# A change to a kernel

A Trainium2 kernel in raw Bass. Each change is traced through the code before it is run; then its result is given, and at the end why.

## The inputs

From the reference program:

~~~python
kernel_name = 'mk_gnn_preln_d2_gnn_r8_3f8e70'
~~~

The reference program's inputs, by name, type and shape:

~~~text
x: float32 [12500, 64]
src: int32 [212500]
dst: int32 [212500]
edge_attr_64: float32 [212500, 64]
L0_gnn_Wl: float32 [3, 64, 64]
L0_gnn_Wr: float32 [3, 64, 64]
L0_gnn_b: float32 [3, 64]
L1_gnn_W0: float32 [128, 64]
L1_gnn_b0: float32 [64]
L1_gnn_W1: float32 [64, 64]
L1_gnn_b1: float32 [64]
L1_gnn_W2: float32 [64, 64]
L1_gnn_b2: float32 [64]
~~~

## The kernel

This version passes the check below. Parts that the changes do not touch are left out, as marked.

~~~python
from contextlib import ExitStack
import concourse.bass as bass
from concourse import mybir
F32 = mybir.dt.float32
F16 = mybir.dt.float16
BF16 = mybir.dt.bfloat16
F8 = mybir.dt.float8e4
F8E5 = mybir.dt.float8e5
I32 = mybir.dt.int32
U8 = mybir.dt.uint8
U16 = mybir.dt.uint16
ALU = mybir.AluOpType
ACT = mybir.ActivationFunctionType
AX = mybir.AxisListType
N = 12500
E = 212500
D = 64
LAYERS = 3
EPS = 1e-5
GP = 125
GT = N // GP
GE = E // GP
P = 128
LO = 125
HI = N // LO
G = 5
NB = 26
DB = 375
BLOCK = DB + LO
SUBS = BLOCK // LO
SKEW = 3
DENSE = NB * DB
TILES_D = DENSE // LO
TILES_S = HI - TILES_D
NG = N // G
NT = NG // LO
DG = DB // G
HI2 = HI // 2
HALF = HI2 * G
COLS = HALF + G
NO_COL = 510
WORDS = HI2 * DB
TRI = 3
QUAD = 4
UNITS = DG // TRI
PER_GROUP = 5
BATCHES = UNITS // PER_GROUP
W = TRI * PER_GROUP
C_WORDS = 63
L_WORDS = 32
ONE_E5 = 0x3C
BYTE_STEP = 0x20
PS_SLOTS = 2
ROW = 425
ROWS = E // ROW
ROW_SLOTS = 13
HEADS = 4
EQ_SLOTS = 3
HT_SLOTS = 6
PARTS = ((0, 8), (8, 12), (12, 16))
COUNT_MAX = 15.5
A_SCALE = 512.0
LOW_SCALE = 2048.0
MAX_H = 60000.0
CHUNKS = 5
CHUNK = HI // CHUNKS
CHUNK_WORDS = WORDS // CHUNKS
SR = 17
NS = E // (LO * SR)
SPAN = 152
S_WORDS = SPAN // 4
SE_WORDS = N + SPAN
GC = TILES_S + 1
FIRST_S = NS - GC
SP_FIRST = DENSE - 2 * LO
# ... lines 76 to 81 stand in the diff
assert HEADS * LO * ROW == E and NO_COL % G == 0 and NT * LO * G == N and PARTS[-1][1] * LO >= NB * DG
assert LO * SR * NS == E and TILES_S == NB - 1 - SKEW and ROW * ROWS == E
def dense_path(nc, x, src, dst, attr, Wl, Wr, b, W0, b0, W1, b1, W2, b2, out, verdict, used, kept):
    with ExitStack() as ctx:
        def sb(name, shape, dt=F32, stack=ctx):
            return stack.enter_context(nc.sbuf_tensor(name, shape, dt))
        def pb(name, shape, dt=F32, stack=ctx):
            return stack.enter_context(nc.psum_tensor(name, shape, dt))
        def sem(name, stack=ctx):
            used.append(stack.enter_context(nc.semaphore(name)))
            return used[-1]
        def pool_dma_sem(name):
            return kept.enter_context(nc.semaphore(name))
        matrix = nc.dram_tensor("matrix", (NB, P, WORDS), U16).ap()
        h_T = [nc.dram_tensor(f"h_T{i}", (D, NB * BLOCK), F32).ap() for i in range(LAYERS)]
        rcnt_d = nc.dram_tensor("rcnt_d", (1, NB * BLOCK), F32).ap()
        rcnt_n = nc.dram_tensor("rcnt_n", (1, N), F32).ap()
        h_tab = [nc.dram_tensor(f"h_tab{i}", (N, 2 * D), F16).ap() for i in range(LAYERS)]
        H_all = [sb(f"H{i}", [P, HI, 2 * D], F16) for i in range(2)]
        H = [h[0:LO, :, :] for h in H_all]
        low = sb("low", [P, NG], F16)
        col = sb("col", [P, NG], F16)
        rel_word = sb("rel_word", [LO, NS * SR], U16)
        rel_value = sb("rel_value", [LO, NS * SR], BF16)
        base_i = sb("base_i", [1, NS], I32)
        base_sp = sb("base_sp", [1, GC], I32)
        gidx = sb("gidx", [P, GC * SR], I32)
        ident = sb("ident", [P, P])
        wl = sb("wl", [P, LAYERS, D])
        wr = sb("wr", [D + 1, LAYERS, D])
        w0a = sb("w0a", [P, D])
        w0v = sb("w0v", [D, D])
        w1 = sb("w1", [D, D])
        w2 = sb("w2", [D, D])
        b01 = sb("b01", [D, 2])
        b2_bc = sb("b2_bc", [LO, D])
        flags = sb("flags", [P, 4])
        ps_build = [pb(f"ps_build{i}", [P, 2, 512]) for i in range(PS_SLOTS)]
        ps_S = [pb(f"ps_S{i}", [P, 512]) for i in range(2)]
        ps_mix = pb("ps_mix", [P, 512])
        ps_turn = pb("ps_turn", [P, 512])
        constants = sem("constants")
        sp_turns, act_turns, pe_turns, pool_turns = sem("sp_turns"), sem("act_turns"), sem("pe_turns"), sem("pool_turns")
        def by_tile(a):
            return a.rearrange("(h p) d -> p h d", p=LO)
        with ExitStack() as part:
            def psb(name, shape, dt=F32):
                return sb("p_" + name, shape, dt, part)
            X = psb("X", [LO, HI, D])
            Y = psb("Y", [LO, HI, D])
            stat = psb("stat", [LO, 3, HI])
            heads_i = psb("heads_i", [LO, HEADS], I32)
            heads_f = psb("heads_f", [LO, HEADS])
            lim_all = psb("lim", [P, NG], U16)
            lim = lim_all[0:LO, :]
            ones = psb("ones", [1, P])
            ones_h = psb("ones_h", [P, 1], BF16)
            limit_i = psb("limit_i", [LO, NT], I32)
            limit = psb("limit", [LO, NT])
            turn_i = psb("turn_i", [1, 2, NB], I32)
            turn = psb("turn", [1, 2, NB])
            row_f = psb("row_f", [LO, NT])
            row_i = psb("row_i", [LO, NT], I32)
            begin_f = psb("begin_f", [LO, NT])
            begin_i = psb("begin_i", [LO, NT], I32)
            rows_all = psb("rows", [P, ROW_SLOTS, ROW], I32)
            rows = rows_all[0:LO, :, :]
            below = psb("below", [LO, 512])
            work = psb("work", [P, 3, NT, P])
# ... lines 151 to 337 left out
            def _(dve):
# ... lines 339 to 368 left out
                nc.vector.tensor_tensor(Y[:, :, :], X[:, :, :], m.unsqueeze(2).broadcast_to((LO, HI, D)),
# ... lines 370 to 377 left out
                nc.vector.tensor_tensor(Y[:, :, :], Y[:, :, :], v.unsqueeze(2).broadcast_to((LO, HI, D)), ALU.mult).then_inc(normed, 1)
# ... lines 379 to 433 left out
                    nc.vector.scalar_tensor_tensor(hi_f[:, at, :], hi_f[:, at, :], float(G), ok[:, at, :], ALU.mult, ALU.add).then_inc(c_ok, 1)
                source(0, *PARTS[0])
                dve.wait_ge(off_copied, len(fours(0, NT)))
                for f in range(G):
                    if f == EQ_SLOTS:
                        source(1, *PARTS[1])
                    if f >= EQ_SLOTS:
                        dve.wait_ge(counted_ok, f - EQ_SLOTS + 1)
                    nc.vector.tensor_scalar(equal[:, f % EQ_SLOTS, :], off_T, float(f), None, ALU.is_equal).then_inc(equal_ok, 1)
                dve.wait_ge(counted_ok, G)
                step(nc.vector.tensor_reduce(flags[0:LO, 0:1], ps_cnt, AX.X, ALU.add))
                step(nc.vector.tensor_scalar(cnt[:, :, :].rearrange("p t f -> p f t"), ps_cnt.rearrange("p (f t) -> p f t", f=G), 1.0, None, ALU.max))
                nc.vector.reciprocal(cnt[:, :, :], cnt[:, :, :]).then_inc(cnt_ok, 1)
                for k in range(2, len(PARTS)):
                    source(k, *PARTS[k])
        A0 = sb("A0", [P, WORDS + DB + 1], U16)
        A1S = sb("A1S", [P, SE_WORDS])
        A1 = A1S[:, :].bitcast(U16)
        def counts(a, q):
            row = a[0:LO, (q // 2) * DB:(q // 2 + 1) * DB].bitcast(F8)
            return row.rearrange("p (w b) -> p w b", b=2)[:, :, q % 2]
        def tile_of(q):
            return q // 2 + HI2 * (q % 2)
        rcb = sb("rcb", [P, BLOCK])
        hT_in = sb("hT_in", [D + 1, BLOCK])
        h_rows = sb("h_rows", [LO, SUBS, D])
        scaled = sb("scaled", [P, BLOCK])
        hT_out = hT_in[0:D, :]
        halves = sb("halves", [LO, SUBS, 2 * D], F16)
        big = sb("big", [LO, SUBS, D])
        top = sb("top", [LO, 2])
        S_sp = sb("S_sp", [P, SP_COLS])
        ramp_s = sb("ramp_s", [LO, SR, S_WORDS], U16)
        here_s = sb("here_s", [LO, SR, S_WORDS], U16)
        onehot_s = sb("onehot_s", [P, 3, SR, S_WORDS], I32)
        chunk_in = [[sem(f"chunk_in{l}_{c}") for c in range(CHUNKS)] for l in range(1, LAYERS)]
        def load_chunk(sp, l, t, c):
            at = slice(c * CHUNK_WORDS, (c + 1) * CHUNK_WORDS)
            sp.dma_start(A0[:, at], matrix[bass.ds(t, 1), :, at].rearrange("o p c -> (o p) c")).then_inc(chunk_in[l - 1][c], 16)
        def hold(eng, turns, sem_, value, *more):
            eng.wait_ge(sem_, value)
            for s_, v_ in more:
                eng.wait_ge(s_, v_)
            eng.sem_inc(turns, 1)
        def fixed(i):
            return isinstance(i, int)
        def has_sparse(j):
            return SKEW <= j < NB - 1 if fixed(j) else True
        def subs(j):
            return SUBS if has_sparse(j) else SUBS - 1
        def dense_rows(a, j):
            return a[bass.ds(j * DB, DB), :].rearrange("(k p) d -> p k d", p=LO)
        def sparse_rows(a, j):
            return a[bass.ds((j - SKEW) * LO + DENSE, LO), :]
        class Node:
            def __init__(self, layer, stack):
                def s(name):
                    return sem(f"{name}{layer}", stack)
                self.summed, self.scaled = s("summed"), s("scaled")
                self.in_, self.hT_in, self.mixed = s("node_in"), s("hT_in"), s("mixed")
                self.gath = [pool_dma_sem(f"gath{layer}_{i}") for i in range(2)]
                self.ghot, self.ghere, self.gsummed, self.gadded, self.gzero = (
                    s("ghot"), s("ghere"), s("gsummed"), s("gadded"), s("gzero"))
                if layer < LAYERS - 1:
                    self.acted, self.turned, self.high, self.resid, self.low, self.placed = (
                        s("acted"), s("turned"), s("high"), s("resid"), s("low"), s("placed"))
                    self.step, self.copied, self.stored, self.rows_d, self.rows_s = (
                        s("node_step"), s("copied"), s("stored"), s("rows_d"), s("rows_s"))
        def gather_pool(pool, nd, l, G2):
            nc.gpsimd.memset(S_sp[:, :], 0.0).then_inc(nd.gzero, 1)
            for g in range(GC):
# ... lines 505 to 510 stand in the diff
            pool.wait_ge(nd.gath[0], 16 * SR * ((GC + 1) // 2))
            pool.wait_ge(nd.gath[1], 16 * SR * (GC // 2))
        def gather_dve_hot(dve, nd, u, *free):
            at = bass.ds((u + (FIRST_S - 1)) * SR, SR)
            for s_, v_ in free:
                dve.wait_ge(s_, v_)
            if not (fixed(u) and u == 1):
                dve.wait_ge(nd.ghot, u - 1)
            nc.vector.tensor_tensor(here_s[:, :, :], ramp_s[:, :, :], rel_word[:, at].unsqueeze(2).broadcast_to((LO, SR, S_WORDS)),
                                    ALU.is_equal).then_inc(nd.ghere, 1)
            if not (fixed(u) and u == 1):
                dve.wait_ge(nd.gsummed, u - 1)
            dve.wait_ge(nd.ghere, u)
            nc.vector.tensor_tensor(onehot_s[0:LO, 2, :, :], here_s[:, :, :],
                                    rel_value[:, at].unsqueeze(2).broadcast_to((LO, SR, S_WORDS)), ALU.mult).then_inc(nd.ghot, 1)
        def gather_pe_sum(pe, nd, u, m, par, G2, to):
            slot = 1 - par
            more = [(nd.gath[slot], (m + par) * (16 * SR))]
            if not (fixed(u) and u == 1):
                more.append((nd.gadded, u - 1))
            hold(pe, pe_turns, nd.ghot, u, *more)
            for r in range(SR):
                last = nc.tensor.matmul(to, G2[slot][0:LO, 2 * D * r:2 * D * (r + 1)], onehot_s[0:LO, 2, r, :].bitcast(F8E5),
                                        start=r == 0, stop=r == SR - 1)
            last.then_inc(nd.gsummed, 1)
        def gather_dve_add(dve, nd, u, of):
            base = dve.value_load(base_sp[0:1, bass.ds(u - 1, 1)], min_val=0, max_val=SP_COLS - SPAN)
            at = S_sp[:, bass.ds(base, SPAN)]
            dve.wait_ge(nd.gsummed, u)
            if fixed(u) and u == 1:
                dve.wait_ge(nd.gzero, 1)
            nc.vector.tensor_tensor(at, at, of, ALU.add).then_inc(nd.gadded, 1)
            dve.wait_ge(nd.gadded, u)
        def node_pe_mix(pe, nd, l, j):
            hold(pe, pe_turns, nd.scaled, j + 1, (nd.hT_in, 16 * j + 16))
            for k in range(subs(j)):
                to, at = ps_mix[0:LO, D * k:D * (k + 1)], slice(LO * k, LO * (k + 1))
                nc.tensor.matmul(to, scaled[:, at], wl[:, l, :], start=True, stop=False)
                last = nc.tensor.matmul(to, hT_in[:, at], wr[:, l, :], start=False, stop=True)
            last.then_inc(nd.mixed, 1)
        def node_pe_turn(pe, nd, j):
            hold(pe, pe_turns, nd.acted, j + 1)
            for k in range(subs(j)):
                last = nc.tensor.transpose(ps_turn[0:D, LO * k:LO * (k + 1)], h_rows[:, k, :], ident[0:LO, 0:LO])
            last.then_inc(nd.turned, 1)
        def node_dve_scale(dve, nd, j, bank):
            dve.wait_ge(nd.in_, 16 * j + 16)
            dve.wait_ge(nd.summed, j + 1)
            dense = nc.vector.tensor_tensor(scaled[:, 0:DB], ps_S[bank][:, 0:DB], rcb[:, 0:DB], ALU.mult)
            if has_sparse(j):
                nc.vector.scalar_tensor_tensor(scaled[:, DB:BLOCK], S_sp[:, bass.ds((j - SKEW) * LO + (DENSE - SP_FIRST), LO)], 1.0 / A_SCALE,
                                               rcb[:, DB:BLOCK], ALU.mult, ALU.mult).then_inc(nd.scaled, 1)
            else:
                dense.then_inc(nd.scaled, 1)
        def node_act_relu(act, nd, j):
            n = subs(j)
            mixed = ps_mix[0:LO, 0:n * D].rearrange("p (k d) -> p k d", d=D)
            act.wait_ge(nd.mixed, j + 1)
            if not (fixed(j) and j == 0):
                act.wait_ge(nd.placed, j)
                act.wait_ge(nd.rows_d, j * 16)
            if not (fixed(j) and j <= SKEW):
                act.wait_ge(nd.rows_s, (j - SKEW) * 16)
            nc.scalar.activation(halves[:, 0:n, 0:D], mixed, ACT.Relu).then_inc(nd.high, 1)
            nc.scalar.activation(h_rows[:, 0:n, :], mixed, ACT.Relu).then_inc(nd.acted, 1)
# ... lines 576 to 622 left out
        with ExitStack() as part:
# ... lines 624 to 631 left out
            G2 = [of_tail(SR * 2 * D) for i in range(2)]
# ... lines 633 to 637 left out
            half_of = spare[:, 10 * DG:11 * DG].bitcast(F32)
            word_of = sb("word_of", [P, 2, DG], U16, part)
            rowmax = sb("rowmax", [P, NB], F32, part)
            def bs(name):
                return sem("b_" + name, part)
            ramp_ok, onehots, built, rows_ok = bs("ramp_ok"), bs("onehots"), bs("built"), bs("rows_ok")
            act_evacuated, dve_evacuated = bs("act_evacuated"), bs("dve_evacuated")
            code_step, here_step = bs("code_step"), bs("here_step")
            a_stored = [bs("a_stored0"), bs("a_stored1")]
            nd = Node(0, part)
            A = [A0[:, :], A1]
            windows = [p_[:, :, :].rearrange("p b (w c) -> p (b w) c", c=256)[:, 0:TRI, 0:COLS] for p_ in ps_build]
            countrow = [a[:, WORDS:WORDS + DB] for a in A]
            gsum = ps_mix[:, SUBS * D:SUBS * D + SPAN]
            block = part.enter_context(nc.Block())
            def turns(eng, body):
                for i in range(6):
                    body(i // 2, i % 2)
                with eng.Fori(3, NB // 2 - 1) as m:
                    body(m, 0)
                    body(m, 1)
                for i in range(NB - 2, NB + 2):
                    body(i // 2, i % 2)
            def does(i, lag):
                return 0 <= i - lag < NB if fixed(i) else True
            def has_chunk(i):
                return 1 <= i <= GC if fixed(i) else True
            def by_dve(k):
                return k % PER_GROUP == PER_GROUP - 1
            def evacuated_by(i, k):
                if by_dve(k):
                    return dve_evacuated, i * BATCHES + k // PER_GROUP + 1
                return act_evacuated, i * (UNITS - BATCHES) + k - k // PER_GROUP + 1
            def words_of(par, k):
                return A[par][:, 0:WORDS + DB].rearrange("p (h g f) -> p g h f", h=HI2 + 1, f=G)[:, TRI * k:TRI * (k + 1), :, :]
            def counted(par, k):
                return windows[(par + k) % PS_SLOTS].rearrange("p g (h f) -> p g h f", f=G)
            @block.sync
            def _(sp):
                def body(m, par):
                    i = m * 2 + par
                    if does(i, 1):
                        hold(sp, sp_turns, act_evacuated, i * (UNITS - BATCHES))
                        hold(sp, sp_turns, dve_evacuated, i * BATCHES)
                        for c in range(CHUNKS):
                            at = slice(c * CHUNK_WORDS, (c + 1) * CHUNK_WORDS)
                            sp.dma_start(matrix[bass.ds(i - 1, 1), :, at].rearrange("o p c -> (o p) c"),
                                         A[1 - par][:, at]).then_inc(a_stored[1 - par], 16)
                        node_sp_load(sp, nd, 0, i - 1)
                    if does(i, 2):
                        node_sp_rows(sp, nd, 0, i - 2)
                        node_sp_store(sp, nd, 0, i - 2)
                    if does(i, 1):
                        node_sp_load_turned(sp, nd, 0, i - 1)
                    if fixed(i) and i == NB:
                        sp.wait_ge(a_stored[0], 16 * CHUNKS * (NB // 2))
                        sp.wait_ge(nd.summed, NB - 1)
                        for c in range(CHUNKS):
                            load_chunk(sp, 1, 0, c)
                turns(sp, body)
                sp.wait_ge(a_stored[1], 16 * CHUNKS * (NB // 2))
                node_sp_all_stored(sp, nd)
            @block.gpsimd
            def _(pool):
                nc.gpsimd.iota(ramp[:, :, :], pattern=[[0, W], [1, C_WORDS]], base=0, channel_multiplier=0).then_inc(ramp_ok, 1)
                nc.gpsimd.iota(ramp_s[:, :, :], pattern=[[0, SR], [1, S_WORDS]], base=0, channel_multiplier=0).then_inc(ramp_ok, 1)
                nc.gpsimd.memset(onehot_c[:, :, :, C_WORDS:C_WORDS + 1], ONE_E5).then_inc(ramp_ok, 1)
                nc.gpsimd.memset(base[:, 1, :], ONE_E5).then_inc(ramp_ok, 1)
                gather_pool(pool, nd, 0, G2)
                for s_ in prep_sems:
                    pool.sem_clear(s_)
            @block.tensor
            def _(pe):
                pe.wait_ge(ramp_ok, 5)
                def body(m, par):
                    i = m * 2 + par
                    for k in range(UNITS):
                        if does(i, 0):
                            batch = k // PER_GROUP
                            slot = (par + batch) % 2
                            if k % PER_GROUP == 0:
                                hold(pe, pe_turns, onehots, i * BATCHES + batch + 1)
                            if k >= PS_SLOTS:
                                hold(pe, pe_turns, *evacuated_by(i, k - PS_SLOTS))
                            elif not (fixed(i) and i == 0):
                                hold(pe, pe_turns, *evacuated_by(i - 1, k + UNITS - PS_SLOTS))
                            for g in range(TRI):
                                w = k % PER_GROUP * TRI + g
                                last = nc.tensor.matmul(windows[(par + k) % PS_SLOTS][:, g, :], onehot_l[:, slot, w, :].bitcast(F8E5),
                                                        onehot_c[:, slot, w, :].bitcast(F8E5)[:, 0:COLS], start=True, stop=True)
                            last.then_inc(built, 1)
                        if does(i, 1):
                            if k == 0:
                                more = [(nd.scaled, i - 2)] if not (fixed(i) and i < 3) else []
                                hold(pe, pe_turns, act_evacuated, i * (UNITS - BATCHES), (dve_evacuated, i * BATCHES), *more)
                            for q in range(QUAD * k, QUAD * k + QUAD):
                                last = nc.tensor.matmul(ps_S[1 - par][:, 0:DB], H[0][:, tile_of(q), :], counts(A[1 - par], q),
                                                        start=q == 0, stop=q == HI - 1)
                                if q == HI - 1:
                                    last.then_inc(nd.summed, 1)
                        if does(i, 2) and k == 4:
                            node_pe_mix(pe, nd, 0, i - 2)
                        if does(i, 2) and k == 9:
                            node_pe_turn(pe, nd, i - 2)
                        if has_chunk(i) and k == 20:
                            gather_pe_sum(pe, nd, i, m, par, G2, gsum)
                turns(pe, body)
            @block.scalar
            def _(act):
                def body(m, par):
                    i = m * 2 + par
                    for k in range(UNITS):
                        if does(i, 0) and not by_dve(k):
                            more = []
                            if k == 0 and not (fixed(i) and i < 2):
                                more = [(nd.summed, i - 1)]
                                more.append((rows_ok, i - 1))
                                more.append((a_stored[par], (i - par) * (8 * CHUNKS)))
                            hold(act, act_turns, built, i * UNITS + k + 1, *more)
                            nc.scalar.activation(words_of(par, k), counted(par, k), ACT.Copy).then_inc(act_evacuated, 1)
                        if does(i, 2) and k == 5:
                            node_act_relu(act, nd, i - 2)
                        if does(i, 2) and k == 11:
                            node_act_low(act, nd, i - 2)
                            node_act_turn(act, nd, i - 2)
                turns(act, body)
            @block.vector
            def _(dve):
                nc.vector.memset(hT_in[D:D + 1, :], 1.0).then_inc(ramp_ok, 1)
                dve.wait_ge(ramp_ok, 5)
                def code(i):
                    at = bass.ds(i * DG, DG)
                    def step(ins, k):
                        ins.then_inc(code_step, 1)
                        dve.wait_ge(code_step, i * 8 + k)
                    if not (fixed(i) and i == 0):
                        dve.wait_ge(onehots, i * BATCHES)
# ... lines 775 to 782 left out
                def batch_of(i, b, slot):
                    n = i * BATCHES + b
                    at = slice(b * W, (b + 1) * W)
                    if not (fixed(i) and i == 0 and b < 2):
                        dve.wait_ge(built, (n - 1) * PER_GROUP)
# ... lines 788 to 801 left out
                def body(m, par):
                    i = m * 2 + par
                    for b in range(BATCHES):
# ... lines 805 to 811 left out
                        if does(i, 1) and b == 0:
                            dve.wait_ge(act_evacuated, i * (UNITS - BATCHES))
# ... lines 814 to 823 left out
                        if does(i, 0):
                            k = b * PER_GROUP + PER_GROUP - 1
                            dve.wait_ge(built, i * UNITS + k + 1)
# ... lines 827 to 837 left out
        G2 = [low[:, 0:SR * 2 * D], col[:, 0:SR * 2 * D]]
# ... lines 839 to 842 left out
        ps_sum = [ps_build[1][:, k, 0:SPAN] for k in range(2)]
        gsum = ps_build[0][:, 1, 0:SPAN]
        class Chunk:
            def __init__(self, half, slot, shift):
                self.half, self.slot, self.shift, self.e = half, slot, shift, half * 2 + slot
                self.s = (self.e + FIRST_E) % NS if fixed(half) else self.e + shift
                self.early = fixed(half) and half == 0
            def act_fetch(self, act):
                rows_ = attr.rearrange("(s p r) d -> s p r d", p=LO, r=SR)[bass.ds(self.s, 1), :, :, :].rearrange("o p r d -> (o p) r d")
                act.dma_start(edges[0:DMA_P, self.slot, :, :], rows_[0:DMA_P, :, :]).then_inc(edges_in[self.slot], 16)
                act.dma_start(edges[DMA_P:LO, self.slot, :, :], rows_[DMA_P:LO, :, :]).then_inc(edges_in[self.slot], 16)
            def act_high(self, act):
                act.wait_ge(edges_in[self.slot], (self.half + 1) * 32)
                if not self.early:
                    act.wait_ge(esummed, self.e - 1)
                nc.scalar.activation(edge_halves[:, self.slot, :, 0:D], edges[:, self.slot, :, :], ACT.Copy).then_inc(ehigh, 1)
            def act_low(self, act):
                act.wait_ge(eresid, self.e + 1)
                nc.scalar.activation(edge_halves[:, self.slot, :, D:2 * D], edges[:, self.slot, :, :], ACT.Copy,
                                     scale=LOW_SCALE).then_inc(esplit, 1)
                act.wait_ge(esplit, self.e + 1)
                if not (fixed(self.e) and self.e + 2 >= NS):
                    Chunk(self.half + 1, self.slot, self.shift).act_fetch(act)
            def dve_hot(self, dve, *free):
                at = bass.ds(self.s * SR, SR)
                dve.wait_ge(edges_in[self.slot], (self.half + 1) * 32)
                nc.vector.tensor_reduce(emax[:, bass.ds(self.s, 1)], edges[:, self.slot, :, :], AX.XY, ALU.max,
                                        apply_absolute_value=True).then_inc(emaxed, 1)
                if not (fixed(self.e) and self.e == 0):
                    dve.wait_ge(hot, self.e)
                for s_, v_ in free:
                    dve.wait_ge(s_, v_)
                nc.vector.tensor_tensor(here_s[:, :, :], ramp_s[:, :, :], rel_word[:, at].unsqueeze(2).broadcast_to((LO, SR, S_WORDS)),
                                        ALU.is_equal).then_inc(ehere, 1)
                dve.wait_ge(emaxed, self.e + 1)
                dve.wait_ge(ehigh, self.e + 1)
                nc.vector.tensor_tensor(edges[:, self.slot, :, :], edges[:, self.slot, :, :], edge_halves[:, self.slot, :, 0:D],
                                        ALU.subtract).then_inc(eresid, 1)
                if not self.early:
                    dve.wait_ge(esummed, self.e - 1)
                dve.wait_ge(ehere, self.e + 1)
                nc.vector.tensor_tensor(onehot_s[0:LO, self.slot, :, :], here_s[:, :, :],
                                        rel_value[:, at].unsqueeze(2).broadcast_to((LO, SR, S_WORDS)), ALU.mult).then_inc(hot, 1)
            def pe_sum(self, pe):
                waits = [(esplit, self.e + 1)]
                if not self.early:
                    waits.append((eadded, self.e - 1))
                hold(pe, pe_turns, hot, self.e + 1, *waits)
                for r in range(SR):
                    last = nc.tensor.matmul(ps_sum[self.slot], edge_halves[:, self.slot, r, :], onehot_s[0:LO, self.slot, r, :].bitcast(F8E5),
                                            start=r == 0, stop=r == SR - 1)
                last.then_inc(esummed, 1)
            def dve_add(self, dve):
                base = dve.value_load(base_i[0:1, bass.ds(self.s, 1)], min_val=0, max_val=N - 1)
                at = SE[:, bass.ds(base, SPAN)]
                dve.wait_ge(esummed, self.e + 1)
                if self.early and self.slot == 0:
                    dve.wait_ge(zeroed, 1)
                nc.vector.tensor_tensor(at, at, ps_sum[self.slot], ALU.add).then_inc(eadded, 1)
                dve.wait_ge(eadded, self.e + 1)
        def layer(l):
            last_layer = l == LAYERS - 1
            with ExitStack() as part:
                def ls(name):
                    return sem(f"l{l}_{name}", part)
                def lsb(name, shape, dt=F32):
                    return sb(f"l{l}_{name}", shape, dt, part)
                loaded = chunk_in[l - 1]
                nd = Node(l, part)
                consumed = [ls(f"consumed{c}") for c in range(CHUNKS - 1)] + [nd.summed]
                if last_layer:
                    st = lsb("st", [LO, 3, SUBS])
                    rest = H_all[1][:, :, :].rearrange("p h d -> p (h d)").bitcast(F32)
                    spare = rest[0:LO, :]
                    x1, xc, sq, x1b, result, x_in = [spare[:, SUBS * D * k:SUBS * D * (k + 1)].rearrange("p (k d) -> p k d", d=D) for k in range(6)]
                    h2T, y0, y1 = [spare[0:D, 2 * BLOCK + BLOCK * k:3 * BLOCK + BLOCK * k] for k in range(2, 5)]
                    agg = rest[:, 7 * BLOCK:8 * BLOCK]
                    x_ok, xs_ok, aggd, x1_ok, centred, squared, varied, rooted, normed, turned2, h2_ok = (
                        ls("x_ok"), ls("xs_ok"), ls("aggd"), ls("x1_ok"), ls("centred"), ls("squared"), ls("varied"), ls("rooted"),
                        ls("normed"), ls("turned2"), ls("h2_ok"))
                    p0, y0_ok, p1, y1_ok, p2, x1b_ok, out_ok, out_d, out_s, step = (
                        ls("p0"), ls("y0_ok"), ls("p1"), ls("y1_ok"), ls("p2"), ls("x1b_ok"), ls("out_ok"),
                        ls("out_d"), ls("out_s"), ls("step"))
                block = part.enter_context(nc.Block())
                turn0 = (l - 1) * NB
                def turns(eng, body):
                    for i in range(6):
                        body(i // 2, i % 2)
                    if last_layer:
                        with eng.Fori(3, LATE_TURNS // 2 - 1) as m:
                            body(m, 0, FIRST_E - NS)
                            body(m, 1, FIRST_E - NS)
                        after = LATE_TURNS - 2
                    else:
                        with eng.Fori(3, (NS - FIRST_E) // 4 - 1) as m:
                            body(m, 0, FIRST_E)
                            body(m, 1, FIRST_E)
                        body((NS - FIRST_E) // 4 - 1, 0)
                        body((NS - FIRST_E) // 4 - 1, 1)
                        with eng.Fori((NS - FIRST_E) // 4, NB // 2 - 1) as m:
                            body(m, 0, FIRST_E - NS)
                            body(m, 1, FIRST_E - NS)
                        after = NB - 2
                    for i in range(after, NB + 1):
                        body(i // 2, i % 2)
                def multiplies(u):
                    return u < NB if fixed(u) else True
                def has_node(u):
                    return u >= 1 if fixed(u) else True
                def has_gather(u):
                    return 1 <= u <= GC if fixed(u) else True
                def edges_of(m, par, shift_):
                    u = m * 2 + par
                    if fixed(u) and not 0 <= u < (LATE_TURNS if last_layer else NB):
                        return []
                    return [Chunk(u + turn0, k, shift_) for k in range(2)]
                def edges_ahead(m, par, shift_):
                    now = edges_of(m, par, shift_)
                    then = edges_of(m, 1, shift_) if par == 0 else edges_of(m + 1, 0, shift_)
                    return (now[1:], then[:1])
                @block.sync
                def _(sp):
                    if last_layer:
                        sp.wait_ge(zeroed, 1)
                    def body(m, par, shift_=0):
                        u = m * 2 + par
                        def chunk(c):
                            if fixed(u) and u >= NB - 1:
                                if not last_layer and u == NB - 1:
                                    sp.wait_ge(consumed[c], NB)
                                    load_chunk(sp, l + 1, 0, c)
                                return
                            hold(sp, sp_turns, consumed[c], u + 1)
                            load_chunk(sp, l, u + 1, c)
                        chunk(0)
                        if has_node(u) and last_layer:
                            hold(sp, sp_turns, x1_ok, u)
                        if multiplies(u):
                            node_sp_load(sp, nd, l, u)
                            if last_layer:
                                sp.dma_start(x_in[:, 0:SUBS - 1, :], dense_rows(x, u)).then_inc(x_ok, 16)
                                if has_sparse(u):
                                    sp.dma_start(x_in[:, SUBS - 1, :], sparse_rows(x, u)).then_inc(xs_ok, 16)
                            if last_layer or not has_node(u):
                                node_sp_load_turned(sp, nd, l, u)
                        chunk(1)
                        if has_node(u) and not last_layer:
                            node_sp_rows(sp, nd, l, u - 1)
                        chunk(2)
                        if has_node(u) and not last_layer:
                            node_sp_store(sp, nd, l, u - 1)
                        chunk(3)
                        if multiplies(u) and has_node(u) and not last_layer:
                            node_sp_load_turned(sp, nd, l, u)
                        chunk(4)
                        if has_node(u) and last_layer:
                            hold(sp, sp_turns, out_ok, u)
                            sp.dma_start(dense_rows(out, u - 1), result[:, 0:SUBS - 1, :]).then_inc(out_d, 16)
                            if has_sparse(u - 1):
                                sp.dma_start(sparse_rows(out, u - 1), result[:, SUBS - 1, :]).then_inc(out_s, 16)
                    turns(sp, body)
                    if last_layer:
                        sp.wait_ge(out_d, 16 * NB)
                        sp.wait_ge(out_s, 16 * TILES_S)
                    else:
                        node_sp_all_stored(sp, nd)
                @block.gpsimd
                def _(pool):
                    if not last_layer:
                        nc.gpsimd.memset(A1S[:, :], 0.0).then_inc(zeroed, 1)
                    gather_pool(pool, nd, l, G2)
                @block.tensor
                def _(pe):
                    def body(m, bank, shift_=0):
                        u = m * 2 + bank
                        at = dict(zip((50, 86) if fixed(u) and u == 0 else (30, 84) if last_layer else (12, 60), edges_of(m, bank, shift_)))
                        j = u - 1
                        for h in range(HI):
                            c = h // CHUNK
                            if multiplies(u):
                                if h == 0 and not (fixed(u) and u < 2):
                                    hold(pe, pe_turns, nd.scaled, u - 1)
                                if h % CHUNK == 0:
                                    hold(pe, pe_turns, loaded[c], u * 16 + 16)
                                last = nc.tensor.matmul(ps_S[bank][:, 0:DB], H[l % 2][:, tile_of(h), :], counts(A0[:, :], h),
                                                        start=h == 0, stop=h == HI - 1)
                                if h % CHUNK == CHUNK - 1 and h < HI - 1:
                                    last.then_inc(consumed[c], 1)
                                if h == HI - 1:
                                    last.then_inc(nd.summed, 1)
                            if h in at:
                                at[h].pe_sum(pe)
                            if has_gather(u) and h == (97 if last_layer else 92):
                                gather_pe_sum(pe, nd, u, m, bank, G2, gsum)
                            if not has_node(u):
                                continue
                            n = subs(j)
                            if h == (14 if last_layer else 20):
                                node_pe_mix(pe, nd, l, j)
                            if h == 52 and not last_layer:
                                node_pe_turn(pe, nd, j)
                            if last_layer:
                                if h == 58:
                                    hold(pe, pe_turns, normed, u)
                                    for k in range(n):
                                        last2 = nc.tensor.transpose(ps_turn[0:D, LO * k:LO * (k + 1)], xc[:, k, :], ident[0:LO, 0:LO])
                                    last2.then_inc(turned2, 1)
                                if h == 66:
                                    hold(pe, pe_turns, h2_ok, u, (aggd, u))
                                    nc.tensor.matmul(ps_build[0][0:D, 0, 0:n * LO], w0a[:, :], agg[:, 0:n * LO], start=True, stop=False)
                                    nc.tensor.matmul(ps_build[0][0:D, 0, 0:n * LO], w0v[:, :], h2T[:, 0:n * LO], start=False, stop=True).then_inc(p0, 1)
                                if h == 78:
                                    hold(pe, pe_turns, y0_ok, u)
                                    nc.tensor.matmul(ps_build[0][0:D, 0, 0:n * LO], w1[:, :], y0[:, 0:n * LO], start=True, stop=True).then_inc(p1, 1)
                                if h == 90:
                                    hold(pe, pe_turns, y1_ok, u)
                                    for k in range(n):
                                        last2 = nc.tensor.matmul(ps_mix[0:LO, D * (SUBS + k):D * (SUBS + k + 1)], y1[:, LO * k:LO * (k + 1)], w2[:, :],
                                                                 start=True, stop=True)
                                    last2.then_inc(p2, 1)
                    turns(pe, body)
                @block.scalar
                def _(act):
                    first = Chunk(turn0, 0, 0)
                    if not last_layer:
                        first.act_fetch(act)
                        Chunk(turn0, 1, 0).act_fetch(act)
                    first.act_high(act)
                    first.act_low(act)
                    def body(m, par, shift_=0):
                        u = m * 2 + par
                        j = u - 1
                        second, next_ = edges_ahead(m, par, shift_)
                        if not last_layer:
                            for c in second:
                                c.act_high(act)
                            for c in second:
                                c.act_low(act)
                            if has_node(u):
                                node_act_relu(act, nd, j)
                                node_act_low(act, nd, j)
                            for c in next_:
                                c.act_high(act)
                            if has_node(u):
                                node_act_turn(act, nd, j)
                            for c in next_:
                                c.act_low(act)
                            return
                        if has_node(u):
                            n = subs(j)
                            act.wait_ge(centred, u)
                            nc.scalar.activation(sq[:, 0:n, :], xc[:, 0:n, :], ACT.Square).then_inc(squared, 1)
                            act.wait_ge(varied, u)
                            nc.scalar.activation(st[:, 1, 0:n], st[:, 1, 0:n], ACT.Sqrt).then_inc(rooted, 1)
                        for c in second:
                            c.act_high(act)
                        if has_node(u):
                            act.wait_ge(turned2, u)
                            nc.scalar.activation(h2T[:, 0:n * LO], ps_turn[0:D, 0:n * LO], ACT.Relu).then_inc(h2_ok, 1)
# ... lines 1102 to 1531 left out
~~~

## The check

Each version is built for the chip and then run in the instruction-level simulator with its race detector on. The run must end, and the outputs must be finite and agree with the reference within bounds. A version can fail by a data race, a semaphore race, a deadlock, NaN or inf, wrong values, a read of memory that it has not written, or a refusal by the build. The simulator fills memory that was never written with NaN and refuses most reads of bytes that still belong to an earlier tile. The race detector takes semaphore waits and drains, with what follows from them, as order. Queue order serves between TensorE's matmuls and transposes, except in the row-tile case below; on another engine it does not order a compute instruction's write after an earlier compute instruction's read, whatever the distance. It also counts as data races, when nothing orders them, two engines on one PSUM bank and 32-partition quadrant, reads included; two matmuls from different row tiles of one tiling mode into one bank and quadrant; and two Pool instructions in which different Q7 cores both read or both write the same 16 partitions, the cores being counted from each operand's start partition. A wait on an engine's compute instruction covers its earlier compute instructions. Most reads of SBUF or PSUM bytes last written under another tensor's name are refused, padding included.

## Change 1, to the kernel above

~~~diff
--- before.py
+++ after.py
@@ -76,6 +76,7 @@
 SP_COLS = N - SP_FIRST + SPAN
 FIRST_E = FIRST_S - 1
 LATE = 2
+ON_WAY = 3
 EARLY_ALL = 2 * NB
 LATE_TURNS = (NS - EARLY_ALL) // LATE
 DMA_P = 112
@@ -505,6 +506,10 @@
                 if g >= 2:
                     pool.wait_ge(nd.gsummed, g - 1)
                 for r in range(SR):
+                    if r >= ON_WAY:
+                        pool.wait_ge(nd.gath[g % 2], 16 * (SR * (g // 2) + r - ON_WAY + 1))
+                    elif g >= 1:
+                        pool.wait_ge(nd.gath[(g - 1) % 2], 16 * (SR * ((g - 1) // 2) + SR + r - ON_WAY + 1))
                     nc.gpsimd.indirect_dma_start(
                         out=G2[g % 2][:, 2 * D * r:2 * D * (r + 1)], out_offset=None, in_=h_tab[l][:, :],
                         in_offset=bass.IndirectOffsetOnAxis(ap=gidx[:, SR * g + r:SR * g + r + 1], axis=0)).then_inc(nd.gath[g % 2], 16)
~~~

### Trace

1. Hunk 1 adds the constant `ON_WAY = 3`, which touches no memory. Hunk 2, in `gather_pool`, adds one Pool wait before nearly every `indirect_dma_start`. For `r >= 3` it waits on `nd.gath[g % 2]`, and for `r < 3` with `g >= 1` on the other parity's semaphore. No buffer, bank, shape or index changes, and the DMA and its increment stay as they were.

2. Constants. TILES_S = NB - 1 - SKEW = 26 - 1 - 3 = 22, so GC = 23 and SR = 17. Parity 0 takes 12 gathers (g = 0, 2, ..., 22) and parity 1 takes 11. The closing waits `16 * SR * ((GC + 1) // 2)` = 3264 and `16 * SR * (GC // 2)` = 2992 equal everything issued on each semaphore.

3. Can a new wait ask for more than has been issued? For g = 0, r = 3 the target is 16 * (0 + 3 - 3 + 1) = 16, with three DMAs issued (48). For g = 0, r = 16 it is 16 * 14 = 224, with 16 issued (256).
For g = 1, r = 0 the semaphore is gath[0], target 16 * (0 + 17 + 0 - 2) = 240 of 272. For r = 2 the target is 272 of 272.
For g = 12, r = 5 it is 16 * (102 + 3) = 1680, with 107 issued (1712). For g = 22, r = 16 it is 16 * (187 + 14) = 3216, with 203 issued (3248).
Every target is reachable by DMAs already issued, and those DMAs wait for nothing later on the Pool. No deadlock comes from this hunk.

4. Does the pacing disturb the gather's reuse of G2? `pool.wait_ge(nd.gsummed, g - 1)` still stands before the inner loop. Gather g = 2 waits for one sum, which is the sum of chunk 0. The write into `G2[g % 2]` therefore still follows the PE's reads of that slot, and no memory access moves earlier.

5. Is the PE's own wait still exact? `gather_pe_sum` waits on `nd.gath[slot]` for `(m + par) * (16 * SR)`. At u = 1 (m = 0, par = 1) this is gath[0] >= 272, and at u = 2 it is gath[1] >= 272. Gather g + 2 on the same semaphore cannot start until that chunk's sum has been counted, so only 17 * 16 increments exist at that point and all must land. This wait can be met in one way only.

6. Do the new waits have that property? At g = 0, r = 3 DMAs 0, 1 and 2 have all been issued onto gath[0] with `.then_inc(nd.gath[g % 2], 16)`, and nothing waited between them. The new wait asks for 16 out of a possible 48. DMA 0's increments can meet it, or DMA 1's, or DMA 2's, or a mixture of partial ones.
The Trainium skill's page on DMA states that DMAs are not ordered by sharing an engine or queue, and that two in flight on one semaphore can let a wait for an earlier one's full count pass on the later one's early increments. So issue order on the Pool does not select DMA 0.

7. Does the ambiguity persist, or does a later wait remove it? At r = 4 the target is 32 with four issued (64). The wait at r = 3 established only a count of 16, so which DMA remains is still open. At g = 1, r = 0 the target is 240 of 272, with two of seventeen allowed missing. At g = 1, r = 2 the target is the full 272, which is unambiguous for gath[0]. By then DMAs 0 and 1 of g = 1 are outstanding on gath[1], and r = 3 waits for 16 of 48 there. The pattern repeats for all 23 gathers in each of the three layers.

8. Does data depend on these waits? The destinations `G2[g % 2][:, 2 * D * r:2 * D * (r + 1)]` are disjoint for different r, and the consumer uses the full count of step 5. Values therefore stay right and no data race appears. The fault is only in the semaphore: a threshold that different unordered increments can reach. The check names that as a failure even where no value hangs on it.

9. Other printed users differ. `edges_in` waits for both DMAs' 32, `a_stored` waits for all five chunk stores, and `chunk_in` has one semaphore per chunk. None of those printed waits takes a partial count among DMAs in flight.

10. Weighing. Deadlock closes by step 3, and data order by steps 4 and 5. What is left is the partial-count wait, first met in layer 0 at g = 0, r = 3 on every schedule, since three DMAs are issued before it. The forecast is a semaphore race on `gath0_0`. The remaining doubt is whether the detector takes Pool-queue DMAs as completing in order.

Verdict before the run: it fails with a semaphore race (chance of passing: 17 in 100).

### Result

The version failed with a semaphore race.

~~~text
SemaphoreRace: Pool (I-1411) waits for semaphore $191 gath0_0 >= 16, which can be met by Pool (I-1402) (incremented it to 16) and also by Pool (I-1408) (incremented it to 48): on hardware the wait may pass after either.
~~~

## Trying a fix

Step 6 found this fault: on `gath0_0`, the Pool wait for 16 at g = 0, r = 3 can be met by I-1402 or by I-1408, whose increment makes 48. Each pacing wait must count every gather already issued on its semaphore.

~~~diff
--- before.py
+++ after.py
@@ -507,8 +507,8 @@
                     pool.wait_ge(nd.gsummed, g - 1)
                 for r in range(SR):
-                    if r >= ON_WAY:
-                        pool.wait_ge(nd.gath[g % 2], 16 * (SR * (g // 2) + r - ON_WAY + 1))
-                    elif g >= 1:
-                        pool.wait_ge(nd.gath[(g - 1) % 2], 16 * (SR * ((g - 1) // 2) + SR + r - ON_WAY + 1))
+                    if r > 0 and r % ON_WAY == 0:
+                        pool.wait_ge(nd.gath[g % 2], 16 * (SR * (g // 2) + r))
+                    elif r == 0 and g >= 1:
+                        pool.wait_ge(nd.gath[(g - 1) % 2], 16 * SR * ((g - 1) // 2 + 1))
                     nc.gpsimd.indirect_dma_start(
                         out=G2[g % 2][:, 2 * D * r:2 * D * (r + 1)], out_offset=None, in_=h_tab[l][:, :],
~~~

The waits now ask for 48 at g = 0, r = 3 and 272 at g = 1, r = 0: everything issued on that semaphore. Later increments follow the wait, and at most three DMAs are in flight. Targets need no later Pool instruction, so no deadlock appears; semaphores and memory stay unchanged. The remaining risk is a second fault hidden behind the first, in code left out. Chance of passing: 93 in 100.

The patched version passed the check.

The run confirms that the full-count waits end the semaphore race, with no second fault behind it; the patched version was not run on a chip. The patch cures the fault and keeps the cap of three. It gives up the sliding window: after every third gather, and at each gather group's end, the Pool waits until none is in flight. "Each pacing wait must count every gather already issued" is too strong as a rule: an issued gather may go uncounted if its increments are ordered after those that the wait counts. By the code, and not run, one semaphore per in-flight slot could keep the sliding window; each wait would then still count every gather issued on its own semaphore.

## Why change 1 failed

The Trainium skill's page on DMA states that, with two DMAs in flight on one semaphore, a wait for the earlier one's count can pass on the later one's early completions. On a DMA semaphore, an increment that a wait does not count is safe if it is ordered after the wait or after the increments that the wait counts; at g = 0, r = 3 those of the two later gathers are ordered after neither. Before the change, the printed waits on `nd.gath` took full counts: `gather_pe_sum` waits for a whole chunk while `nd.gsummed` holds back gather g + 2, and the Pool ends on 3264 and 2992.

On a chip the partial wait could pass early, as the page and the message both say. No data hangs on it, since the destinations are disjoint and the consumer takes full counts; that harmlessness is read from the code, not run.

The trace in hindsight. Steps 6 and 7 decided it, and both hold. The recounted targets of step 3 hold too: 240 of 272 at g = 1, r = 0; 1680 of 1712 at g = 12, r = 5; 3216 of 3248 at g = 22, r = 16. The first result settles step 10's doubt: the detector does not take these Pool DMAs as completing in order. Step 8's claim that values stay right under the partial waits was not tested: the failing run stopped at the semaphore, and the patched version, which passed, has full counts.

To carry over. When a change adds a wait on a DMA semaphore, look at every increment that its threshold leaves out: it is safe if it is ordered after the wait or after the increments counted. A partial count over several unordered DMAs in flight can be met by more than one of them, even if the wait only paces.
